# A change to a kernel

A Trainium2 kernel in Tile for eight cores. Each change is traced through the code before it is run; then its result is given, and at the end why.

## The inputs

From the reference program:

~~~python
kernel_name = 'mk_flamingo_gated_d1_seqx_r2_88a314'
~~~

The reference program's inputs, by name, type and shape, before any split over the cores:

~~~text
x: bfloat16 [4, 2048, 512]
ctx_1024: bfloat16 [4, 128, 512]
g_xattn: bfloat16 [1]
g_ffn: bfloat16 [1]
L0_xattn_Wq: bfloat16 [512, 512]
L0_xattn_bq: bfloat16 [512]
L0_xattn_Wk: bfloat16 [512, 512]
L0_xattn_bk: bfloat16 [512]
L0_xattn_Wv: bfloat16 [512, 512]
L0_xattn_bv: bfloat16 [512]
L0_ffn_Wr: bfloat16 [512, 8]
L0_ffn_br: bfloat16 [8]
L0_ffn_W1: bfloat16 [8, 512, 2048]
L0_ffn_b1: bfloat16 [8, 2048]
L0_ffn_W2: bfloat16 [8, 2048, 512]
L0_ffn_b2: bfloat16 [8, 512]
~~~

## The kernel

This version passes the check below.

~~~python
import contextlib
import itertools
import concourse.bass as bass
from concourse import mybir
from concourse.libnrt import (
    PhysicalAddress,
    get_dma_mask_from_physical,
    logical_to_physical_core_id,
)
BF = mybir.dt.bfloat16
F32 = mybir.dt.float32
U32 = mybir.dt.uint32
AF = mybir.ActivationFunctionType
ALU = mybir.AluOpType
AX = mybir.AxisListType
ET = mybir.EngineType
P = 128
D = 512
KT = D // P
F = 2048
FT = F // P
T = 8
CTX = 128
E = 8
EPS = 1e-5
PRE = 256
SOLO = 7
ORDER = """
st1_1 n1T_pe0 st1_0 n1T_ev0:1 ctxT_pe fill:1 n1T_pe1 ag1_1 ctxT_ev kps ag1_0 n1T_ev1:1 pw1_0 fill:2
wqT_pe1 wqT_ev1:1 k0t_ev wqT_pe0 wqT_ev0 wqT_pe2 st1_3 wqT_pe3 sbp st1_2 ag1_2 ag1_3 wqT_ev2 wqT_ev3
oI2 st1_4 n1T_pe2 sb1 ag1_4 aps n1T_ev2 B0:1 pw1_1 a_ev st1_5 n1T_pe4 n1T_ev4 n1T_pe3 n1T_ev3 acs
ag1_5 tg n1T_pe6 B3:1 n1T_ev6 st1_7 n1T_pe5 B2:1 ac pw1_2 brh n1T_ev5 wr S0 B1 S1 n1T_pe7 st1_6 M0
ag1_7 b1p ag1_6 tgx B4 B5 pw1_3 M1 b1e S2 M2 E0 vps n1T_ev7:1 E1 oI5 B6 R1 PT1 R0 S3 E2 vsb:1 oI3
pTe1 B7 R2 M3 oV3 PT2 pTe2:1 oV2 PT0 oV5 cp3 oI1 pTe0 st2_2 oV1 st2_3 cp5 E3 ag2_2 oI4 st2_5 ag2_3
oV4 cp2 fill:2 oI0 st2_4 pw2_1 cp4 R3 ag2_5 cp1 oV0 ag2_4 fill:1 PT3 oI7 oI6 st2_0 pTe3 cp0 pw2_2
st2_1 oV7 oV6 ag2_0 cp7 n2_2:1 ag2_1 st2_6 n2_4:1 st2_7 pw2_0 ag2_6 cp6 ag2_7 n2_0 pw2_3 n2_1 n2_5:1
n2_3 fill:9 G1 G2 n2T_pe2 n2_6:1 n2T_pe3 G0 n2_7 G5 G7 n2T_ev2:1 G3 G4 G6 gsum lps n2T_pe1 n2T_pe0
n2T_ev1 n2T_ev0 mine n2T_ev3 n2T_pe4 touch lg mx ix n2T_ev4 n2T_pe5 n2T_ev5:1
""".split()
def input_shard_spec():
    return {
        "x": (("core_a", "core_b"), "hbm", None),
        "ctx_1024": (("core_a", "core_b"), None, None),
    }
def rank0_of(arm):
    rank = arm.logical % 8
    dst = logical_to_physical_core_id(arm.logical - rank, arm.node_id_4 & 1, trn_type="TRN2")
    pa = PhysicalAddress.from_phys(dst, node_id=arm.node_id_4)
    mask = get_dma_mask_from_physical(arm.pa.phys, dst)
    return rank, pa, mask
def kernel(tc, ins, outs):
    nc = tc.nc
    x_in = ins["x"][0, :, :].rearrange("(t p) d -> t p d", p=P)
    out_v = outs[0][:, :, :].rearrange("b (h t p) d -> t p (b h) d", h=2, p=P)
    W1 = ins["L0_ffn_W1"]
    W2 = ins["L0_ffn_W2"]
    groups = [list(range(8))]
    with (
        tc.sbuf_pool(name="w", bufs=1) as wp,
        tc.sbuf_pool(name="st", bufs=4) as sp,
        tc.psum_pool(name="ps", bufs=1) as pp,
        contextlib.ExitStack() as es,
    ):
        att = contextlib.ExitStack()
        ap = att.enter_context(tc.sbuf_pool(name="att", bufs=1))
        ctx_sb = ap.tile([P, D], BF, name="ctx_sb")
        wk = ap.tile([P, KT, D], BF, name="wk")
        wq = ap.tile([P, KT, D], BF, name="wq")
        wv = ap.tile([P, KT, D], BF, name="wv")
        xs = [ap.tile([P, 2, D], BF, name=f"x{t}") for t in range(4)]
        w1 = [wp.tile([P, KT, 512], BF, name=f"w1_{c}") for c in range(4)]
        w2 = [wp.tile([P, 4, D], BF, name=f"w2_{c}") for c in range(4)]
        w1p = wp.tile([P, E, KT, PRE], BF, name="w1p")
        pieces = [(t, 0, D) for t in range(T - 3)] + [(t, h * D // 2, (h + 1) * D // 2) for t in (T - 3, T - 2, T - 1) for h in range(2)]
        near, far = [], []
        for j, (t, lo, hi) in enumerate(pieces):
            near.append(wp.tile([P, 3, hi - lo], BF, name=f"near{j}"))
            far.append(wp.tile([P, 4, hi - lo], BF, name=f"far{j}"))
        peer = wp.tile([1, E], F32, name="peer")
        ident = wp.tile([P, P], BF, name="ident")
        warm = ap.tile([P, 512], BF, name="warm")
        ones = wp.tile([P, 1], BF, name="ones")
        sel = wp.tile([P, P], BF, name="sel")
        mhalf = wp.tile([P, 2], F32, name="mhalf")
        dummy = wp.tile([P, 1], F32, name="dummy")
        bq_sb = wp.tile([P, KT], BF, name="bq_sb")
        g_bc = wp.tile([P, 2], BF, name="g_bc")
        bv_row = ap.tile([1, D], BF, name="bv_row")
        b1_raw = ap.tile([P, P], BF, name="b1_raw")
        wr_bf = ap.tile([P, KT, E], BF, name="wr_bf")
        br_bf = wp.tile([1, E], BF, name="br_bf")
        tg = wp.tile([P, 2], F32, name="tg")
        tgx = wp.tile([P, 1], F32, name="tgx")
        wr = wp.tile([P, KT, E], F32, name="wr")
        brh = wp.tile([1, E], F32, name="brh")
        ctxT = ap.tile([P, KT, CTX], BF, name="ctxT")
        k0t = ap.tile([P, KT, CTX], BF, name="k0t")
        wqT = [ap.tile([P, KT, P], BF, name=f"wqT{k}") for k in range(KT)]
        a_sb = ap.tile([P, KT, CTX], BF, name="a_sb")
        sb = ap.tile([P, CTX], F32, name="sb")
        ac_sb = ap.tile([P, KT, CTX], BF, name="ac_sb")
        sd = [ap.tile([P, 2], F32, name=f"sd{g}") for g in range(4)]
        bt = [ap.tile([P, CTX], F32, name=f"bt{t}") for t in range(T)]
        sc = [ap.tile([P, 2, CTX], F32, name=f"sc{g}") for g in range(4)]
        v_sb = ap.tile([P, D], BF, name="v_sb")
        b1T = wp.tile([P, E, FT], F32, name="b1T")
        n1T = [ap.tile([P, KT, P], BF, name=f"n1T{t}") for t in range(T)]
        n2T = [wp.tile([P, KT, 512], BF, name=f"n2T{c}") for c in range(2)]
        x1 = [wp.tile([P, D], F32, name=f"x1_{t}") for t in range(T)]
        nrm = [ap.tile([P, D], BF, name=f"nrm{t}") for t in range(T)]
        bn = [ap.tile([P, 6], F32, name=f"bn{t}") for t in range(2 * T)]
        mv = [ap.tile([P, 2, 2], F32, name=f"mv{g}") for g in range(8)]
        ve = [ap.tile([P, 2], F32, name=f"ve{g}") for g in range(8)]
        rs = [ap.tile([P, 2], F32, name=f"rs{g}") for g in range(8)]
        nb = [ap.tile([P, 1], F32, name=f"nb{t}") for t in range(T)]
        nm = [ap.tile([P, 2], F32, name=f"nm{g}") for g in range(4)]
        sm = [ap.tile([P, 2], F32, name=f"sm{g}") for g in range(4)]
        rsm = [ap.tile([P, 2], F32, name=f"rsm{g}") for g in range(4)]
        pr = [ap.tile([P, 2, CTX], BF, name=f"pr{g}") for g in range(4)]
        pT = [ap.tile([P, 2, P], BF, name=f"pT{g}") for g in range(4)]
        gsum = wp.tile([P, KT], F32, name="gsum")
        mine = wp.tile([1, E], F32, name="mine")
        man = contextlib.ExitStack()
        man.enter_context(tc.manual_schedule())
        nc.gpsimd.memset(ident[:], 0.0)
        nc.gpsimd.affine_select(
            out=ident[:], in_=ident[:], compare_op=ALU.not_equal, fill=1.0, base=0, pattern=[[-1, P]], channel_multiplier=1
        )
        cc = es.enter_context(
            tc.collective(replica_groups=groups, sems=2 * len(pieces) - SOLO + 1, shared_outs=[peer[:]] + [l[:] for l in near + far])
        )
        def xsl(t):
            return xs[t // 2][:, t % 2]
        def ld_x(j):
            nc.sync.dma_start(xs[j][:], x_in[2 * j : 2 * j + 2].rearrange("t p d -> p t d"))
        ld_x(0)
        nc.sync.dma_start(ctx_sb[:], ins["ctx_1024"][0])
        nc.sync.dma_start(wk[:], ins["L0_xattn_Wk"].rearrange("(k p) h -> p k h", p=P))
        nc.sync.dma_start(wq[:], ins["L0_xattn_Wq"].rearrange("(k p) h -> p k h", p=P))
        ld_x(1)
        nc.sync.dma_start(bq_sb[:], ins["L0_xattn_bq"].rearrange("(k p) -> p k", p=P), allow_slow_non_contiguous=True)
        ld_x(2)
        nc.sync.dma_start(wv[:], ins["L0_xattn_Wv"].rearrange("(k p) h -> p k h", p=P))
        ld_x(3)
        nc.sync.dma_start(g_bc[:, 0:1], ins["g_xattn"].rearrange("(o d) -> o d", o=1).broadcast_to([P, 1]))
        nc.sync.dma_start(g_bc[:, 1:2], ins["g_ffn"].rearrange("(o d) -> o d", o=1).broadcast_to([P, 1]))
        nc.sync.dma_start(bv_row[:], ins["L0_xattn_bv"].rearrange("(o d) -> o d", o=1))
        nc.sync.dma_start(b1_raw[:], ins["L0_ffn_b1"].rearrange("e (t f) -> (e t) f", f=P))
        nc.sync.dma_start(wr_bf[:], ins["L0_ffn_Wr"].rearrange("(k p) e -> p k e", p=P))
        nc.sync.dma_start(br_bf[:], ins["L0_ffn_br"].rearrange("(o e) -> o e", o=1))
        for e in range(E):
            nc.sync.dma_start(w1p[:, e], W1[e, :, 0:PRE].rearrange("(k p) f -> p k f", p=P))
        nc.vector.memset(warm[:], 0.0)
        nc.vector.memset(ones[:], 1.0)
        nc.vector.memset(sel[:], 1.0)
        nc.gpsimd.memset(mhalf[:], -0.5)
        nc.scalar.activation(dummy[:], ones[:], AF.Exp)
        ps = {}
        def fill(n, tag="g", bufs=1):
            w = pp.tile([P, 512], F32, name="wps", tag=tag, bufs=bufs)
            for i in range(n):
                nc.tensor.matmul(w[:], warm[:, 0:P], warm[:], start=True, stop=True)
        def touch():
            w = pp.tile([P, 512], F32, name="wps", tag="mm", bufs=3)
            for e in range(E):
                nc.tensor.matmul(w[:, 0:64], w1p[:, e, 0, 0:P], warm[:, 0:64], start=True, stop=True)
        def tpose(key, src):
            tp = pp.tile([P, KT, P], BF, name="tp", tag="tp", bufs=2)
            for k in range(len(src)):
                nc.tensor.transpose(tp[:, k], src[k], ident[:])
            ps[key] = tp
        def bank(key, tag, shape):
            ps[key] = pp.tile(shape, F32, name=key, tag=tag, bufs=3 if tag == "mm" else 2)
            return ps[key]
        def cols(ap_):
            return [ap_[:, k * P : (k + 1) * P] for k in range(KT)]
        def copy(act, out, in_):
            if act:
                nc.scalar.copy(out, in_)
            else:
                nc.vector.tensor_copy(out, in_)
        def power(j):
            nc.gpsimd.tensor_scalar(ve[j][:], mv[j][:, :, 1], EPS, None, ALU.add)
            nc.gpsimd.tensor_tensor(rs[j][:], ve[j][:], mhalf[:], ALU.pow)
        def norm(j, t, src):
            i = t % 2
            nc.vector.tensor_scalar(nrm[t][:], src, mv[j][:, i, 0:1], rs[j][:, i : i + 1], ALU.subtract, ALU.mult)
        def step(op, alt):
            if op == "ctxT_pe":
                tpose("ctxT", cols(ctx_sb))
            elif op == "ctxT_ev":
                copy(not alt, ctxT[:], ps["ctxT"][:])
            elif op == "kps":
                kps = bank(op, "mm", [P, KT, CTX])
                for h in range(KT):
                    for k in range(KT):
                        nc.tensor.matmul(
                            kps[:, h], wk[:, k, h * P : (h + 1) * P], ctxT[:, k], start=(k == 0), stop=(k == KT - 1)
                        )
            elif op == "k0t_ev":
                copy(not alt, k0t[:], ps["kps"][:])
            elif op == "sbp":
                sbp = bank(op, "s", [P, CTX])
                for h in range(KT):
                    nc.tensor.matmul(
                        sbp[:],
                        bq_sb[:, h : h + 1].broadcast_to([P, P]),
                        k0t[:, h],
                        start=(h == 0),
                        stop=(h == KT - 1),
                    )
            elif op == "sb1":
                nc.vector.tensor_scalar(sb[:], ps["sbp"][:], -1.0, None, ALU.mult)
            elif op == "acs":
                acs = bank(op, "s", [P, CTX])
                for k in range(KT):
                    nc.tensor.matmul(acs[:], sel[:], a_sb[:, k], start=(k == 0), stop=(k == KT - 1))
            elif op == "ac":
                nc.vector.scalar_tensor_tensor(
                    ac_sb[:],
                    ps["acs"][:].unsqueeze(1).broadcast_to([P, KT, CTX]),
                    1.0 / D,
                    a_sb[:],
                    ALU.mult,
                    ALU.subtract,
                )
            elif op == "aps":
                aps = bank(op, "mm", [P, KT, CTX])
                for k in range(KT):
                    for h in range(KT):
                        nc.tensor.matmul(aps[:, k], wqT[k][:, h], k0t[:, h], start=(h == 0), stop=(h == KT - 1))
            elif op == "a_ev":
                copy(not alt, a_sb[:], ps["aps"][:])
            elif op == "vps":
                vps = bank(op, "mm", [P, D])
                for k in range(KT):
                    nc.tensor.matmul(vps[:], ctxT[:, k], wv[:, k], start=(k == 0), stop=False)
                nc.tensor.matmul(vps[:], sel[0:1, :], bv_row[:], start=False, stop=True)
            elif op == "tg":
                nc.scalar.activation(tg[:], g_bc[:], AF.Tanh)
            elif op == "tgx":
                nc.gpsimd.tensor_scalar(tgx[:], tg[:, 0:1], float(1.0 / D**0.5), None, ALU.mult)
            elif op == "vsb":
                if alt:
                    nc.scalar.activation(v_sb[:], ps["vps"][:], AF.Identity, scale=tgx[:])
                else:
                    nc.vector.tensor_scalar(v_sb[:], ps["vps"][:], tgx[:], None, ALU.mult)
            elif op == "b1p":
                tpose(op, [b1_raw[:]])
            elif op == "b1e":
                nc.vector.tensor_copy(b1T[:].rearrange("p e t -> p (e t)"), ps["b1p"][:, 0])
            elif op == "wr":
                nc.vector.tensor_copy(wr[:], wr_bf[:])
            elif op == "brh":
                nc.vector.tensor_scalar(brh[:], br_bf[:], 0.5, None, ALU.mult)
            elif op == "gsum":
                nc.vector.tensor_copy(gsum[:], ps["gps"][:, 0:KT])
            elif op == "lps":
                lps = pp.tile([P, 16], F32, name="lps", tag="g", bufs=1)
                for k in range(KT):
                    nc.tensor.matmul(lps[0:1, 0:E], gsum[:, k : k + 1], wr[:, k], start=(k == 0), stop=(k == KT - 1))
                ps[op] = lps
            elif op == "mine":
                nc.vector.scalar_tensor_tensor(
                    mine[:], ps["lps"][0:1, 0:E], 1.0 / 2048, brh[:], ALU.mult, ALU.add
                )
            else:
                kind, t = op.rstrip("0123456789").rstrip("_"), int(op[-1])
                pair(kind, t, alt)
        def pair(kind, t, alt):
            g, i = t // 2, t % 2
            if kind == "wqT_pe":
                tpose(f"wqT{t}", cols(wq[:, t]))
            elif kind == "wqT_ev":
                copy(not alt, wqT[t][:], ps[f"wqT{t}"][:])
            elif kind == "st1":
                nc.vector.bn_stats(bn[t][:], xsl(t))
            elif kind == "ag1":
                nc.vector.bn_aggr(mv[g][:, i], bn[t][:])
            elif kind == "pw1":
                power(t)
                nc.gpsimd.tensor_tensor(sd[t][:], ve[t][:], rs[t][:], ALU.mult)
            elif kind == "B":
                if alt:
                    nc.scalar.activation(bt[t][:], sb[:], AF.Copy, scale=sd[g][:, i : i + 1])
                else:
                    nc.gpsimd.tensor_scalar(bt[t][:], sb[:], sd[g][:, i : i + 1], None, ALU.mult)
            elif kind == "n1T_pe":
                tpose(f"n1T{t}", cols(xsl(t)))
            elif kind == "n1T_ev":
                copy(not alt, n1T[t][:], ps[f"n1T{t}"][:])
            elif kind == "S":
                s = bank(f"s{t}", "s", [P, 2, CTX])
                for j in range(2):
                    for k in range(KT):
                        nc.tensor.matmul(s[:, j], n1T[2 * t + j][:, k], ac_sb[:, k], start=(k == 0), stop=(k == KT - 1))
            elif kind == "M":
                for j in range(2):
                    nc.vector.tensor_tensor_reduce(
                        out=sc[t][:, j],
                        in0=ps[f"s{t}"][:, j],
                        in1=bt[2 * t + j][:],
                        scale=rs[t][:, j : j + 1],
                        scalar=3.0e38,
                        op0=ALU.add,
                        op1=ALU.min,
                        accum_out=nm[t][:, j : j + 1],
                    )
            elif kind == "E":
                for j in range(2):
                    nc.scalar.activation(
                        pr[t][:, j],
                        sc[t][:, j],
                        AF.Exp,
                        bias=nm[t][:, j : j + 1],
                        scale=-1.0,
                        accum_out=sm[t][:, j : j + 1],
                    )
            elif kind == "R":
                nc.vector.reciprocal(rsm[t][:], sm[t][:])
                for j in range(2):
                    nc.vector.tensor_scalar(pr[t][:, j], pr[t][:, j], rsm[t][:, j : j + 1], None, ALU.mult)
            elif kind == "PT":
                tpose(f"pT{t}", [pr[t][:, 0], pr[t][:, 1]])
            elif kind == "pTe":
                copy(not alt, pT[t][:], ps[f"pT{t}"][:, 0:2])
            elif kind == "oI":
                nc.tensor.matmul(bank(f"o{t}", "mm", [P, D])[:], ident[:], xsl(t), start=True, stop=False)
            elif kind == "oV":
                nc.tensor.matmul(ps[f"o{t}"][:], pT[g][:, i], v_sb[:], start=False, stop=True)
            elif kind == "st2":
                nc.vector.bn_stats(bn[T + t][:], x1[t][:] if i else ps[f"o{t}"][:])
            elif kind == "cp":
                nc.scalar.copy(x1[t][:], ps[f"o{t}"][:])
            elif kind == "ag2":
                nc.vector.bn_aggr(mv[4 + g][:, i], bn[T + t][:])
            elif kind == "pw2":
                power(4 + t)
            elif kind == "n2":
                if alt:
                    nc.gpsimd.tensor_scalar(
                        nb[t][:], mv[4 + g][:, i, 0:1], rs[4 + g][:, i : i + 1], -1.0, ALU.mult, ALU.mult
                    )
                    nc.scalar.activation(nrm[t][:], x1[t][:], AF.Identity, bias=nb[t][:], scale=rs[4 + g][:, i : i + 1])
                else:
                    norm(4 + g, t, x1[t][:])
            elif kind == "G":
                if "gps" not in ps:
                    ps["gps"] = pp.tile([P, 16], F32, name="gps", tag="g", bufs=1)
                done.append(t)
                for k in range(KT):
                    nc.tensor.matmul(
                        ps["gps"][:, k : k + 1],
                        nrm[t][:, k * P : (k + 1) * P],
                        ones[:],
                        start=(len(done) == 1 and k == 0),
                        stop=(len(done) == T and k == KT - 1),
                        skip_group_check=True,
                    )
            elif kind == "n2T_pe":
                tpose(f"n2T{t}", cols(nrm[t]))
            elif kind == "n2T_ev":
                copy(not alt, n2T[t // 4][:, :, (t % 4) * P : (t % 4 + 1) * P], ps[f"n2T{t}"][:])
            else:
                raise ValueError(kind)
        done = []
        fill(5)
        for op, _, arg in (o.partition(":") for o in ORDER[: ORDER.index("mine") + 1]):
            if op == "fill":
                fill(int(arg))
            elif op == "warm":
                fill(int(arg), "mm", 3)
            else:
                step(op, bool(arg))
        got = cc.sems[2 * len(pieces) - SOLO]
        for arm in tc.SwitchCoreId([ET.Pool], n=128):
            to = PhysicalAddress(arm.pa.node_id, arm.pa.rid, arm.pa.pnc ^ 1)
            cc.remote_dma(
                peer[:], mine[:], remote_sem=got, pid=to.pnc, routing_id=to.rid, dma_engine_mask=1
            )
        cc.wait_inc(got, 1, acquire=[peer[:]])
        lg = wp.tile([1, E], F32, name="lg")
        mx = wp.tile([1, 8], F32, name="mx")
        ix = wp.tile([1, 8], U32, name="ix")
        warmed = 0
        for op, _, arg in (o.partition(":") for o in ORDER[ORDER.index("mine") + 1 :]):
            if op == "warm":
                fill(int(arg), "mm", 3)
            elif op == "touch":
                touch()
            elif op == "lg":
                nc.vector.tensor_tensor(lg[:], mine[:], peer[:], ALU.add)
            elif op == "mx":
                nc.vector.max(mx[:], lg[:])
            elif op == "ix":
                nc.vector.max_index(ix[:], mx[:], lg[:])
            else:
                step(op, bool(arg))
        e_sp = nc.sync.value_load(ix[0:1, 0:1], min_val=0, max_val=E - 1)
        e_pool = nc.gpsimd.value_load(ix[0:1, 0:1], min_val=0, max_val=E - 1)
        e_pe = nc.tensor.value_load(ix[0:1, 0:1], min_val=0, max_val=E - 1)
        b1 = wp.tile([P, FT], F32, name="b1")
        nc.gpsimd.tensor_copy(b1[:], b1T[:, bass.ds(e_pool, 1), :].rearrange("p o t -> p (o t)"))
        for c in range(4):
            lo = PRE if c == 0 else 0
            nc.sync.dma_start(
                w1[c][:, :, lo:],
                W1[bass.ds(e_sp, 1), :, c * 512 + lo : (c + 1) * 512].rearrange("o (k p) f -> p (o k) f", p=P),
            )
        for c in range(4):
            nc.sync.dma_start(
                w2[c][:],
                W2[bass.ds(e_sp, 1), c * 512 : (c + 1) * 512, :].rearrange("o (k p) f -> p (o k) f", p=P),
            )
        hT = {}
        turn = itertools.cycle((("mm", 3), ("s", 2), ("mm", 3), ("s", 2), ("mm", 3)))
        def acc():
            tag, n = next(turn)
            return pp.tile([P, 512], F32, name="ps", tag=tag, bufs=n)
        def mm1(c, f):
            ps = acc()
            for k in range(KT):
                if f * P < PRE:
                    wt = w1p[:, bass.ds(e_pe, 1), k, f * P : (f + 1) * P].rearrange("p o f -> p (o f)")
                else:
                    wt = w1[f // 4][:, k, (f % 4) * P : (f % 4 + 1) * P]
                nc.tensor.matmul(ps[:], wt, n2T[c][:, k], start=(k == 0), stop=(k == KT - 1))
            h = (wp if f * P < PRE else fp).tile([P, 512], BF, name=f"hT{f}", bufs=2 if f * P < PRE else 1)
            hT[c, f] = h
            if f % 2:
                nc.vector.tensor_scalar(h[:], ps[:], b1[:, f : f + 1], 0.0, ALU.add, ALU.max)
            else:
                nc.scalar.activation(h[:], ps[:], AF.Relu, bias=b1[:, f : f + 1])
        npre = PRE // P
        mm1(0, 0)
        for t in (6, 7):
            step(f"n2T_pe{t}", False)
            step(f"n2T_ev{t}", t == 7)
        mm1(0, 1)
        for f in range(npre):
            mm1(1, f)
        man.close()
        att.close()
        fp = es.enter_context(tc.sbuf_pool(name="ffn", bufs=1, reuse_waits="tile"))
        b2_bc = fp.tile([P, D], BF, name="b2_bc")
        nc.sync.dma_start(b2_bc[:], ins["L0_ffn_b2"][bass.ds(e_sp, 1), :].broadcast_to([P, D]))
        tb2 = fp.tile([P, D], F32, name="tb2")
        nc.gpsimd.tensor_scalar(tb2[:], b2_bc[:], tg[:, 1:2], None, ALU.mult)
        for t in range(T):
            nc.gpsimd.tensor_tensor(x1[t][:], x1[t][:], tb2[:], ALU.add)
        if True:
            for c in range(2):
                for f in range(npre, FT):
                    mm1(c, f)
                for j, (t, lo, hi) in enumerate(pieces):
                    if t // 4 != c:
                        continue
                    y = acc()
                    tt = t % 4
                    for f in range(FT):
                        nc.tensor.matmul(
                            y[:, 0 : hi - lo],
                            hT[c, f][:, tt * P : (tt + 1) * P],
                            w2[f // 4][:, f % 4, lo:hi],
                            start=(f == 0),
                            stop=(f == FT - 1),
                        )
                    ot = fp.tile([P, hi - lo], BF, name=f"ot{j}")
                    nc.vector.scalar_tensor_tensor(
                        ot[:], y[:, 0 : hi - lo], tg[:, 1:2], x1[t][:, lo:hi], ALU.mult, ALU.add
                    )
                    nc.scalar.dma_start(out_v[t, :, 0, lo:hi], ot[:])
                    rn, rf = (cc.sems[j], cc.sems[j]) if j < SOLO else (cc.sems[2 * j - SOLO], cc.sems[2 * j - SOLO + 1])
                    for arm in tc.SwitchCoreId([ET.Pool, ET.SP], n=256):
                        rank, pa, mask = rank0_of(arm)
                        if rank:
                            close = rank < 4
                            cc.remote_dma(
                                near[j][:, rank - 1] if close else far[j][:, rank - 4],
                                ot[:],
                                remote_sem=rn if close else rf,
                                pid=pa.pnc,
                                routing_id=pa.rid,
                                dma_engine_mask=mask,
                            )
                        else:
                            if j < SOLO:
                                cc.wait_inc(rn, 80, acquire=[near[j][:], far[j][:]])
                            else:
                                cc.wait_inc(rn, 48, acquire=[near[j][:]])
                            nc.sync.dma_start(out_v[t, :, 1:4, lo:hi], near[j][:])
                            if j >= SOLO:
                                cc.wait_inc(rf, 32, acquire=[far[j][:]])
                            nc.sync.dma_start(out_v[t, :, 4:8, lo:hi], far[j][:])
~~~

## The check

Each version is built for the chip and then run in the instruction-level simulator with its race detector on. The run must end, and the outputs must be finite and agree with the reference within bounds. A version can fail by a data race, a semaphore race, a deadlock, NaN or inf, wrong values, a read of memory that it has not written, or a refusal by the build. The simulator fills memory that was never written with NaN and refuses most reads of bytes that still belong to an earlier tile. Tile gives a tile its slot at its first write; tiles of one tag take their slots in the order in which the code first writes them, while other ready work may be reordered; a deadlock over slots is found when the kernel is built. The race detector takes semaphore waits and drains, with what follows from them, as order. Queue order serves between TensorE's matmuls and transposes, except in the row-tile case below; on another engine it does not order a compute instruction's write after an earlier compute instruction's read, whatever the distance. It also counts as data races, when nothing orders them, two engines on one PSUM bank and 32-partition quadrant, reads included; two matmuls from different row tiles of one tiling mode into one bank and quadrant; and two Pool instructions in which different Q7 cores both read or both write the same 16 partitions, the cores being counted from each operand's start partition. A wait on an engine's compute instruction covers its earlier compute instructions. Most reads of SBUF or PSUM bytes last written under another tensor's name are refused, padding included.

## Change 1, to the kernel above

~~~diff
--- before.py
+++ after.py
@@ -33,9 +33,9 @@
 ag1_7 b1p ag1_6 tgx B4 B5 pw1_3 M1 b1e S2 M2 E0 vps n1T_ev7:1 E1 oI5 B6 R1 PT1 R0 S3 E2 vsb:1 oI3
 pTe1 B7 R2 M3 oV3 PT2 pTe2:1 oV2 PT0 oV5 cp3 oI1 pTe0 st2_2 oV1 st2_3 cp5 E3 ag2_2 oI4 st2_5 ag2_3
 oV4 cp2 fill:2 oI0 st2_4 pw2_1 cp4 R3 ag2_5 cp1 oV0 ag2_4 fill:1 PT3 oI7 oI6 st2_0 pTe3 cp0 pw2_2
-st2_1 oV7 oV6 ag2_0 cp7 n2_2:1 ag2_1 st2_6 n2_4:1 st2_7 pw2_0 ag2_6 cp6 ag2_7 n2_0 pw2_3 n2_1 n2_5:1
-n2_3 fill:9 G1 G2 n2T_pe2 n2_6:1 n2T_pe3 G0 n2_7 G5 G7 n2T_ev2:1 G3 G4 G6 gsum lps n2T_pe1 n2T_pe0
-n2T_ev1 n2T_ev0 mine n2T_ev3 n2T_pe4 touch lg mx ix n2T_ev4 n2T_pe5 n2T_ev5:1
+st2_1 oV7 oV6 ag2_0 cp7 n2_2:1 ag2_1 st2_6 n2_4:1 st2_7 pw2_0 ag2_6 cp6 ag2_7 n2_5:1 n2_3:1 n2_0
+pw2_3 n2_1 fill:4 G2 G4 n2T_pe2 G0 n2T_pe0 G1 n2_7 n2_6 n2T_ev0:1 n2T_ev2 G5 G7 G6 G3 n2T_pe1 gsum
+lps n2T_pe3 n2T_ev1 mine n2T_ev3 n2T_pe4 touch lg mx ix n2T_ev4 n2T_pe5 n2T_ev5:1
 """.split()
 def input_shard_spec():
     return {
~~~

### Trace

1. Only the `ORDER` string changes.
   - Line one: `n2_5:1 n2_3:1 n2_0` now follow `ag2_7`. `n2_3` gains the flag, so it moves from VectorE to Pool plus ScalarE and touches `nb3`, `nrm3`, `rs[5]` and `mv[5]`.
   - Line two: `pw2_3 n2_1 fill:4`, then G2, G4, pe2, G0, pe0, G1, and `n2_7 n2_6`. `n2_6` loses its flag and moves to VectorE. `n2T_ev0:1` moves to VectorE and `n2T_ev2` to ScalarE. G5, G7, G6, G3 and `n2T_pe1` follow, then `gsum`. Tags touched are "g" (1 slot) and "tp" (2 slots).
   - Line three: `lps n2T_pe3 n2T_ev1 mine n2T_ev3`; the rest is as before.

2. Is any op lost or doubled? The n2 ops are 2, 4, 5, 3, 0, 1, 7, 6: eight. The G ops are 2, 4, 0, 1, 5, 7, 6, 3: eight. The transposes are pe2, pe0, pe1, pe3, pe4, pe5, with 6 and 7 issued by the later loop. The copies are ev0, ev2, ev1, ev3, ev4, ev5. `ORDER.index("mine")` still finds one entry, with `gsum` and `lps` before it. The set is complete.

3. Are the statistics written before each moved n2? `n2_5` uses `mv[6]` and `rs[6]`: `ag2_4`, `ag2_5` and `pw2_2` (`power(4 + t)`, index 6) stand earlier. `n2_3` uses index 5: `ag2_2`, `ag2_3`, `pw2_1`. `n2_0` and `n2_1` use index 4, from `pw2_0` after `ag2_0` and `ag2_1`. `n2_6` and `n2_7` use index 7, and `pw2_3` comes before both, after `ag2_6` and `ag2_7`. Each `x1[t]` has its `cp` earlier, `cp6` and `cp7` included. No read precedes its writer.

4. Is the new engine form legal for `n2_3:1`? It runs `nc.gpsimd.tensor_scalar(nb[t][:], ...)` on SBUF [P,1] operands, then an Identity activation with [P,1] bias and scale: the form `n2_2:1` uses with the same `rs[5]` and `mv[5]`. The result x·rs − mean·rs equals `norm` up to rounding. `n2_6` takes `norm(7, 6, x1[6])`, all SBUF. `nb3` replaces `nb6`, 8 bytes each before padding, and all eight `nb` tiles are allocated either way, so space does not grow.

5. Does tag "g" hold up? `fill:4` writes a `wps` tile and no instruction reads it; the next tile is `gps`, first written at G2. No fill stands between G2 and `gsum`, so the single slot is kept through all eight groups. `lps` needs the slot back, and `gsum`, its last reader, precedes it in the code. VectorE reaches `gsum` after n2_0, n2_1, n2_7, n2_6 and ev0; none of these waits for `lps`. No cycle closes here.

6. Do the accumulations start properly? `done` is [2] at G2, so k=0 carries start and clears the bank's bits; columns 1 to 3 meet clear bits and overwrite. G4, a middle group, finds all four columns set and adds. G3 makes `len(done) == T`, and its k=3 stops. The Trainium skill's PSUM page states this clear-once, overwrite-or-add rule for disjoint columns. The sum order changes only fp32 rounding.

7. Tag "tp": pe2 and pe0 take both slots, the earlier `pT3` having been read by `pTe3`. ev0 and ev2 follow in the code before pe1. pe1 and pe3 reuse these slots; ev1 and ev3 precede pe4 in the code; ev4 precedes pe5's eviction. Could TensorE block at pe1? ev2 sits on ScalarE after n2_5 and n2_3; ev0 on VectorE after n2_7 and n2_6, whose Pool work `pw2_3` waits only on `ag2_6` and `ag2_7`. Neither copy needs G3 or pe1. At pe3, both earlier copies again suffice.

8. Bank conflict: ev2 on ScalarE beside ev0 on VectorE? Each `tp` tile is 4×128×2 = 1024 bytes, padded to its own bank. `gps` and `lps` sit in tag "g"'s bank, so `gsum` and `mine` meet only TensorE accesses tied by data dependence. The copies write disjoint 128-column ranges of `n2T[0]`, which Tile's tracked dependencies deliver to `mm1`.

9. Does the exchange alter? `mine` still waits on `lps`, the Pool send on `mine`, and `lg` on `wait_inc(got, 1, acquire=[peer[:]])`. No semaphore or count changes.

10. No fault was found. The riskiest new access is `lps` taking the one "g" slot; `nc.vector.tensor_copy(gsum[:], ps["gps"][:, 0:KT])` ahead of it releases the slot. A residual risk is an expert choice flipped by rounding. The forecast is a pass.

Verdict before the run: it passes the check (chance of passing: 94 in 100).

### Result

The version passed the check.

## Why change 1 passed

A near version deadlocked:

~~~text
concourse.bass_interp.DeadlockException: Deadlock detected!
Tile wps_674 (needed by I-675, InstMatmult from kernel.py::162) is waiting for a slot of tag 'g' of pool 'ps' (bufs=1); all of that tag's slots are held by gps_660.
If the tiles on a line above must be live at the same time, raise bufs= for their tag or give some of them another tag.
Core 0, ins I-676, InstMatmult from kernel.py::162 deadlocked waiting for instruction I-675, InstMatmult from kernel.py::162 to start in instruction I-676
Core 0, ins I-677, InstMatmult from kernel.py::352 deadlocked waiting for instruction I-676, InstMatmult from kernel.py::162 to start in instruction I-677
[cut]
~~~

From that version to this one:

~~~diff
--- before.py
+++ after.py
@@ -35,5 +35,5 @@
 oV4 cp2 fill:2 oI0 st2_4 pw2_1 cp4 R3 ag2_5 cp1 oV0 ag2_4 fill:1 PT3 oI7 oI6 st2_0 pTe3 cp0 pw2_2
 st2_1 oV7 oV6 ag2_0 cp7 n2_2:1 ag2_1 st2_6 n2_4:1 st2_7 pw2_0 ag2_6 cp6 ag2_7 n2_5:1 n2_3:1 n2_0
-pw2_3 n2_1 G2 G4 n2T_pe2 fill:2 G0 n2T_pe0 G1 n2_7 n2_6 n2T_ev0:1 n2T_ev2 G5 G7 G6 G3 n2T_pe1 gsum
+pw2_3 n2_1 fill:4 G2 G4 n2T_pe2 G0 n2T_pe0 G1 n2_7 n2_6 n2T_ev0:1 n2T_ev2 G5 G7 G6 G3 n2T_pe1 gsum
 lps n2T_pe3 n2T_ev1 mine n2T_ev3 n2T_pe4 touch lg mx ix n2T_ev4 n2T_pe5 n2T_ev5:1
 """.split()
~~~

The place most easily broken is tag "g" of pool `ps`, which has `bufs=1` and serves three users: the `wps` tile of `fill`, `gps`, and `lps`. `gps` takes the slot at its first write, in G2, and keeps it until its last reader, `nc.vector.tensor_copy(gsum[:], ps["gps"][:, 0:KT])`. That copy needs all eight groups. Here `fill:4` stands before G2, no fill stands between G2 and `gsum`, and `lps` comes after `gsum`. The slot therefore passes from `wps` to `gps` to `lps` in code order.

The near version put `fill:2` after G4 and `n2T_pe2`. The message names it: `wps_674`, needed by I-675, waits for a slot of tag 'g' held by `gps_660`. I-676 waits for I-675 and I-677 for I-676; I-677 is likely the first matmul of G0. The release of `gps` needs `gsum`, which needs the groups queued behind that fill, so the wait is circular. The message supplies the rule: a tag's tile waits while all of its slots are held. The single slot is set in the code, and the message prints it as `bufs=1`.

On a chip. No chip run of this version is shown, and a pass in the simulator leaves that open.

The trace in hindsight. The forecast was right. Step 5 decided it: "No fill stands between G2 and `gsum`" is exactly the line the near version broke, and its release of `gps` before `lps` also holds.

Step 4 is false in one number: "8 bytes each" for `nb3` and `nb6`; they are [P, 1] in F32, so 4 bytes per partition. Its conclusion of no growth stands. Step 10 calls the taking of the "g" slot by `lps` a new access, but `gsum lps` stood in that order before the change too.

The recounts of the eight n2 and eight G ops, the indices 4 to 7, the 1024-byte `tp` tiles and the two `tp` slots hold.

The result settles, for this check, the doubt in step 10 about an expert choice flipped by rounding. Step 8 relied on Tile's tracked dependencies for `mm1`, which the pass supports.

To carry over. When filler matmuls are moved in a hand-ordered schedule, check whether their tile shares a single-slot tag with a live accumulator, and keep them outside the span from its first write to its last read.
